# A change to a kernel

A Trainium2 kernel in raw Bass. Each change is traced through the code before it is run; then its result is given, and at the end why.

## The inputs

From the reference program:

~~~python
kernel_name = 'mk_flamingo_gated_d1_seqx_r4_2e12b6'
~~~

The reference program's inputs, by name, type and shape:

~~~text
x: float32 [2, 512, 256]
ctx_1024: float32 [2, 1024, 256]
mask_BxSxS2_bk1: bool [2, 512, 1024]
g_xattn: float32 [1]
g_ffn: float32 [1]
L0_xattn_Wq: float32 [256, 1024]
L0_xattn_Wk: float32 [256, 1024]
L0_xattn_Wv: float32 [256, 1024]
L0_xattn_Wo: float32 [1024, 256]
L0_xattn_bo: float32 [256]
L0_ffn_Wg: float32 [256, 8]
L0_ffn_bg: float32 [8]
L0_ffn_W1: float32 [8, 256, 256]
L0_ffn_b1: float32 [8, 256]
L0_ffn_W2: float32 [8, 256, 256]
L0_ffn_b2: float32 [8, 256]
~~~

## The kernel

This version passes the check below. Parts that the changes do not touch are left out, as marked.

~~~python
from contextlib import ExitStack
import math
import concourse.bass as bass
from concourse import mybir
ALU = mybir.AluOpType
ACT = mybir.ActivationFunctionType
AX = mybir.AxisListType
F32 = mybir.dt.float32
BF16 = mybir.dt.bfloat16
I32 = mybir.dt.int32
U8 = mybir.dt.uint8
U16 = mybir.dt.uint16
P = 128
EPS = 1e-5
class Visit:
    def __init__(self, sem, kind):
# ... lines 17 to 22 left out
        self.v_ps = sem(f"v_ps_{kind}")
        self.v_act = sem(f"v_act_{kind}")
        self.v_dve = sem(f"v_dve_{kind}")
# ... lines 26 to 34 left out
        self.o_ready = sem(f"o_ready_{kind}")
# ... lines 36 to 57 left out
        self.earlier = part("earlier", [P, qt, e])
# ... lines 59 to 64 left out
def flamingo_kernel(nc, x, ctx_in, mask, g_xattn, g_ffn, wq, wk, wv, wo, bo, wg, bg, w1, b1, w2, b2, out):
    B, N, D = x.shape
    S = ctx_in.shape[1]
    INNER = wq.shape[1]
    DH = 64
    H = INNER // DH
    E, _, I = w1.shape
    SCALE = DH ** -0.5
    BIG = 3.3e38
    LARGEST = 3.4e38
    DC = D // P
# ... lines 76 to 79 left out
    CK = 256
    KT = CK // P
    NC = S // CK
    KB = 64
    NB = S // KB
    WB = 3
    WK = WB * KB
# ... lines 87 to 99 left out
    with ExitStack() as stack:
        def sb(name, shape, dt=F32):
            return stack.enter_context(nc.sbuf_tensor(name, shape, dt))
        def sem(name):
            return stack.enter_context(nc.semaphore(name))
# ... lines 105 to 120 left out
        before = sb("before", [P, P])
# ... lines 122 to 155 left out
        ctxT = sb("ctxT", [P, DC, CK])
        k_sb = sb("k_sb", [P, M, CK])
        v_sb = sb("v_sb", [P, KT, INNER])
        maskneg = sb("maskneg", [P, QT, CK], BF16)
        probs = sb("probs", [P, PB, 2, 2, CK])
        pT = sb("pT", [P, 2, 2, KT, CK])
        xn = pT[:].rearrange("p a h k n -> p (a h k n)").rearrange("p (t d) -> p t d", d=D)
# ... lines 163 to 201 left out
        bank = [s_bank[0][:, 0], s_bank[0][:, 1], s_bank[1][:, 0], s_bank[1][:, 1]] + [b[:] for b in one_bank]
        s_x = [sem(f"s_x{b}") for b in range(B)]
        s_wq = sem("s_wq")
        s_mask = [sem(f"s_mask{b}") for b in range(B)]
        s_wk = sem("s_wk")
        s_wv = sem("s_wv")
        s_small = sem("s_small")
        ident_ready = sem("ident_ready")
        pool_step = sem("pool_step")
        route_const = sem("route_const")
        var_ready = sem("var_ready")
        std_ready = sem("std_ready")
        ln_ready = sem("ln_ready")
        dve_step = sem("dve_step")
        pro_ps = sem("pro_ps")
        pro_act = sem("pro_act")
        pro_dve = sem("pro_dve")
        visit_part = sem("visit_part")
        visit_ps = sem("visit_ps")
        visit_ready = sem("visit_ready")
        gate_ready = sem("gate_ready")
        xb_ready = sem("xb_ready")
        s_first_ctx = [sem(f"s_first_ctx{b}") for b in range(B)]
        visits_listed = sem("visits_listed")
        first = Visit(sem, "first")
        later = Visit(sem, "later")
        visit_done = sem("visit_done")
        merge_arg = sem("merge_arg")
        merge_exp = sem("merge_exp")
        merge_step = sem("merge_step")
        merge_w = sem("merge_w")
        merge_ps = sem("merge_ps")
        merged = sem("merged")
        attn_done = sem("attn_done")
        s_wo = sem("s_wo")
        s_w1 = sem("s_w1")
        s_w2 = sem("s_w2")
        q_ps = sem("q_ps")
        q_act = sem("q_act")
        q_dve = sem("q_dve")
        wo_ready = sem("wo_ready")
        x2_ready = sem("x2_ready")
        xn2_ready = sem("xn2_ready")
        xt2_ps = sem("xt2_ps")
        xt2_sb = sem("xt2_sb")
        logit_ps = sem("logit_ps")
        count_ready = sem("count_ready")
        rank_ps = sem("rank_ps")
        place_ready = sem("place_ready")
        table_ready = sem("table_ready")
        s_empty = sem("s_empty")
        s_b1 = sem("s_b1")
        s_b2 = sem("s_b2")
        b1_ps = sem("b1_ps")
        b1_ready = sem("b1_ready")
        rank_taken = sem("rank_taken")
        s_sorted = sem("s_sorted")
        over_ready = sem("over_ready")
        over_listed = sem("over_listed")
        experts = [Experts(sem, name, loads) for name, loads in (("first", 1), ("second", E), ("over", 1))]
# ... lines 262 to 270 stand in the diff
        def k_dst(u):
            return k_sb[:, 2 * u - 2:2 * u, :].rearrange("p m k -> p (m k)"), bank[u % 4]
        def v_dst(v):
            half = INNER // 512
            return v_sb[:, v // half, (v % half) * 512:(v % half + 1) * 512], bank[4 + v]
        WIDE = P
        wide_keys = (slice(0, WIDE), slice(WK - WIDE, WK))
        left_keys = (slice(WIDE, WK), slice(0, KB))
        def window_probs(u):
            return probs[:, u % PB].rearrange("p i h k -> p (i h k)")[:, 0:4 * WK]
        def window_part(u, i, h):
            return window_probs(u)[:, (2 * i + h) * WK:(2 * i + h + 1) * WK]
# ... lines 283 to 289 stand in the diff
        @block.sync
        def _(sp):
            def load_x(b):
                sp.dma_start(x_sb[:, b * QT:(b + 1) * QT, :],
                             x[b].rearrange("(q p) d -> p q d", p=P)).then_inc(s_x[b], 16)
            def load_mask(b):
                sp.dma_start(mask_sb[:, b * QT:(b + 1) * QT, :],
                             mask[b].rearrange("(q p) k -> p q k", p=P)).then_inc(s_mask[b], 16)
            load_x(0)
            sp.dma_start(wq_sb[:], wq.rearrange("(c p) n -> p c n", p=P)).then_inc(s_wq, 16)
            load_mask(0)
            for b in range(1, B):
                load_x(b)
                load_mask(b)
            sp.dma_start(wk_sb[:], wk.rearrange("(c p) n -> p c n", p=P)).then_inc(s_wk, 16)
            sp.dma_start(wv_sb[:], wv.rearrange("(c p) n -> p c n", p=P)).then_inc(s_wv, 16)
            done = sp.alloc_register("sp_done")
            sp.reg_mov(done, 0)
            left = sp.alloc_register("sp_left")
            chunk = sp.alloc_register("sp_chunk")
            def load_ctx(b, slot, c):
                return sp.dma_start(ctx_sb[:, slot], ctx_in[b, bass.ds(c * CK, CK), :].rearrange("(t p) d -> p t d", p=P))
            def load_first_ctx():
                sp.wait_ge(visits_listed, 1)
                for b in range(B):
                    load_ctx(b, b, sp.value_load(visit[0:1, b, 1:2], min_val=0, max_val=NC - 1)).then_inc(s_first_ctx[b], 16)
            def load_window_ctx():
                for b in range(B):
                    w = sp.value_load(window[0:1, b:b + 1], min_val=0, max_val=NB - WB)
                    sp.dma_start(ctx_sb[:, b, 0, :], ctx_in[b, bass.ds(w * KB, WIDE), :]).then_inc(s_first_ctx[b], 16)
                    sp.dma_start(ctx_sb[0:KB, b, 1, :], ctx_in[b, bass.ds(w * KB + WIDE, KB), :])\
                        .then_inc(s_first_ctx[b], 16)
            chunk_rows = sorted_rows.rearrange("(e k p) r -> p e k r", e=E, p=P)
            def load_w2():
                sp.dma_start(w2_sb, w2.rearrange("e (c p) d -> p e c d", p=P)).then_inc(s_w2, 16)
            def read_rows(g, i, a, z):
                sp.dma_start(srow[g][:, a:z, :], chunk_rows[:, a:z, g, :]).then_inc(experts[g].s_rows[i], 16)
            def later_chunks(b):
                sp.reg_mov(left, sp.value_load(visit[0:1, b, 0:1], min_val=1, max_val=NC))
                sp.reg_add(left, left, -1)
                sp.wait_ge(first.ctxT_ps, b + 1)
                with sp.Fori(0, NC - 1) as i:
                    with sp.If(sp.snap(left) > 0):
                        n = sp.snap(done)
                        c = sp.value_load(visit[0:1, b, bass.ds(i + 2, 1)], min_val=0, max_val=NC - 1)
                        sp.wait_ge(later.ctxT_ps, n + 1)
                        load_ctx(b, b, c).then_inc(later.s_ctx, 16)
                        sp.reg_add(done, done, 1)
                        sp.reg_add(left, left, -1)
                    with sp.Else():
                        sp.nop()
            def rest(later_too):
                if later_too:
                    load_first_ctx()
                else:
                    load_window_ctx()
                sp.dma_start(wo_sb[:], wo.rearrange("(m p) d -> p m d", p=P)).then_inc(s_wo, 16)
# ... lines 347 to 367 left out
                    if e >= 2:
                        sp.wait_ge(experts[1].s_rows[e - 2], 16)
                    read_rows(1, e, e, e + 1)
                sp.wait_ge(over_ready, 1)
                with sp.If(sp.value_load(over_any[0:1, 0:1], min_val=0, max_val=1) > 0):
                    sp.wait_ge(over_listed, 1)
                    used = sp.value_load(over_used[0:1, 0:1], min_val=0, max_val=NV)
                    for k in range(NV):
                        with sp.If(used > k):
                            if k > 0:
                                sp.wait_ge(experts[2].s_rows[0], 16 * k)
                            sp.reg_mov(chunk, sp.value_load(over_chunk[0:1, k:k + 1], min_val=0, max_val=E * CH - 1))
                            c = sp.snap(chunk, min_val=0, max_val=E * CH - 1)
                            sp.dma_start(srow[2][:, k, :], sorted_rows[bass.ds(c * P, P), :])\
                                .then_inc(experts[2].s_rows[0], 16)
                        with sp.Else():
                            sp.nop()
                with sp.Else():
                    sp.nop()
                for e in range(E - 2, E):
                    sp.wait_ge(experts[1].s_rows[e], 16)
            sp.wait_ge(visit_ready, 1)
            with sp.If(sp.value_load(one_each[0:1, 0:1], min_val=0, max_val=1) > 0):
                rest(False)
            with sp.Else():
                rest(True)
        @block.gpsimd
        def _(pool):
            nc.gpsimd.memset(ident[:], 0.0).then_inc(pool_step, 1)
            nc.gpsimd.memset(eps[:], EPS).then_inc(ident_ready, 1)
            nc.gpsimd.memset(ones[:], 1.0).then_inc(ident_ready, 1)
            for e in range(E):
                nc.gpsimd.memset(first_w[:, e:e + 1], float(E - e)).then_inc(ident_ready, 1)
            pool.wait_ge(pool_step, 1)
            nc.gpsimd.affine_select(out=ident[:], in_=ident[:], compare_op=ALU.not_equal, fill=1.0, base=0,
                                    pattern=[[-1, P]], channel_multiplier=1).then_inc(ident_ready, 1)
            nc.gpsimd.iota(rows[:, :, TOKEN:RW].rearrange("p t o -> p (t o)").bitcast(I32), pattern=[[P, TT]], base=0,
                           channel_multiplier=1)
            nc.gpsimd.iota(tile_start[:], pattern=[[P, STEPS]], base=2 * P, channel_multiplier=0,
                           allow_small_or_imprecise_dtypes=True)
            nc.gpsimd.iota(chunk_row[:], pattern=[[CH * P, E]], base=0, channel_multiplier=0,
                           allow_small_or_imprecise_dtypes=True)
            nc.gpsimd.iota(tile_second[:], pattern=[[1, NV]], base=2, channel_multiplier=0,
                           allow_small_or_imprecise_dtypes=True)
            nc.gpsimd.iota(tile_no[:], pattern=[[1, NV]], base=0, channel_multiplier=0,
                           allow_small_or_imprecise_dtypes=True)
            nc.gpsimd.iota(block_no[:], pattern=[[1, NB]], base=0, channel_multiplier=0,
                           allow_small_or_imprecise_dtypes=True)
            nc.gpsimd.iota(block_left[:], pattern=[[1, NB]], base=-NB, channel_multiplier=0,
                           allow_small_or_imprecise_dtypes=True)
            nc.gpsimd.iota(e_before[:], pattern=[[-1, E], [1, E]], base=0, channel_multiplier=0,
                           allow_small_or_imprecise_dtypes=True)
            nc.gpsimd.memset(before[:], 1.0).then_inc(pool_step, 1)
            pool.wait_ge(pool_step, 2)
            nc.gpsimd.tensor_scalar(e_before[:], e_before[:], 0.0, None, ALU.is_lt)
            nc.gpsimd.affine_select(out=before[:], in_=before[:], compare_op=ALU.is_gt, fill=0.0, base=0,
# ... lines 424 to 429 stand in the diff
            pool.wait_ge(pool_step, 3)
            nc.gpsimd.tensor_tensor(x_sb, x_sb, bo_sb[:].unsqueeze(1).broadcast_to([P, TT, D]),
                                    ALU.add).then_inc(xb_ready, 1)
            done = pool.alloc_register("pool_done")
            pool.reg_mov(done, 0)
            left = pool.alloc_register("pool_left")
            def scatter(tt):
                nc.gpsimd.indirect_dma_start(out=sorted_rows, in_=rows[:, tt, :], in_offset=None,
                                             out_offset=bass.IndirectOffsetOnAxis(
                                                 ap=routes[tt // QT].place[:, tt % QT:tt % QT + 1], axis=0))\
                    .then_inc(s_sorted, 16)
            def add_b2(g, p, e):
                pool.wait_ge(experts[g].sxn_ready, p + 1)
                nc.gpsimd.tensor_tensor(srow[g][:, p, 0:D], srow[g][:, p, 0:D], b2_sb[:, e, :], ALU.add)\
                    .then_inc(experts[g].b2_added, 1)
            out_rows = out.rearrange("b n d -> (b n) d")
            def put_out(g, p):
                pool.wait_ge(experts[g].y_taken, p + 1)
                nc.gpsimd.indirect_dma_start(out=out_rows, in_=srow[g][:, p, 0:D], in_offset=None,
                                             out_offset=bass.IndirectOffsetOnAxis(
                                                 ap=srow[g][:, p, TOKEN:RW].bitcast(I32), axis=0),
                                             bounds_check=T - 1, oob_is_err=False).then_inc(s_out, 16)
            def normalise(S, g, keys, also):
                for u in range(PER):
                    part = probs[:, u % PB].rearrange("p i h k -> p (i h k)")[:, 0:4 * keys]\
                        .rearrange("p (n k) -> p n k", n=4)
                    pool.wait_ge(S.r_col_ready, g + (u + 1))
                    nc.gpsimd.tensor_tensor(part, part, r_col[:, u % PB].rearrange("p i h -> p (i h)")
                                            .unsqueeze(2).broadcast_to([P, 4, keys]), ALU.mult).then_inc(S.pn_ready, 1)
                    also(u)
            def sort_first_batch(u):
                if u == 0:
                    pool.wait_ge(s_empty, 16 * CH)
                    pool.wait_ge(place_ready, 1)
                    for q in range(2):
                        scatter(q)
                elif u in (4, 6):
                    scatter(u // 2)
            def nothing(u):
                pass
            def later_visits(b):
                pool.reg_mov(left, pool.value_load(visit[0:1, b, 0:1], min_val=1, max_val=NC))
                pool.reg_add(left, left, -1)
                with pool.Fori(0, NC - 1):
                    with pool.If(pool.snap(left) > 0):
                        normalise(later, pool.snap(done) * PER, CK, nothing)
                        pool.reg_add(done, done, 1)
                        pool.reg_add(left, left, -1)
                    with pool.Else():
                        pool.nop()
            def rest(later_too):
                if later_too:
                    pool.wait_ge(visits_listed, 1)
                for b in range(B):
                    normalise(first, b * PER, CK if later_too else WK, nothing if b == 0 else sort_first_batch)
                    if later_too:
# ... lines 486 to 524 left out
        def _(act):
# ... lines 526 to 542 left out
            def take_xt2(tt):
                act.wait_ge(xt2_ps, tt + 1)
                nc.scalar.copy(xnT[:, :, tt * P:(tt + 1) * P],
                               xt2_bank(tt).rearrange("p (c n) -> p c n", c=DC)).then_inc(xt2_sb, 1)
            std1(0)
            act.wait_ge(pro_ps, 1)
            nc.scalar.copy(xnT[:, 0, 0:N], bank[4]).then_inc(pro_act, 1)
            done = act.alloc_register("act_done")
            act.reg_mov(done, 0)
            left = act.alloc_register("act_left")
            def take_q(b, m):
                act.wait_ge(q_ps, b * M + m + 1)
                nc.scalar.copy(q_sb[:, b, m, :], bank[m % 4]).then_inc(q_act, 1)
            def take_exp(S, g, u, sums, tiles=(0, 1)):
                m, j = u // 2, u % 2
                for i in tiles:
                    act.wait_ge(S.negm_ready, 4 * g + (4 * u + 2 * i + 2))
                    for h in range(2):
                        at = (slice(None), 2 * j + i, slice(2 * m + h, 2 * m + h + 1))
                        last = nc.scalar.activation(probs[:, u % PB, i, h, :], probs[:, u % PB, i, h, :], ACT.Exp,
                                                    bias=sums[0][at], scale=-1.0, accum_out=sums[1][at])
                if i == 1:
                    last.then_inc(S.probs_ready, 1)
            def take_pT(S, g, u):
                act.wait_ge(S.ptrans_ready, g * 2 + (2 * u + 1))
                if u >= 2:
                    act.wait_ge(S.o_ready, g + (u - 1))
                nc.scalar.copy(pT[:, u % 2, 0].rearrange("p t n -> p (t n)"), bank[4]).then_inc(S.pT_act, 1)
            def take_o(S, g, u, slot):
                act.wait_ge(S.o_ready, g + (u + 1))
                nc.scalar.copy(*o_dst(slot, u)).then_inc(S.o_act, 1)
            def take_ctxT(S, n):
                act.wait_ge(S.ctxT_ps, n + (2 if S is later else 1))
                nc.scalar.copy(ctxT[:].rearrange("p c k -> p (c k)"), bank[0]).then_inc(S.ctxT_ready, 1)
            def take_window_ctxT(b):
                act.wait_ge(first.ctxT_ps, b + 1)
                nc.scalar.copy(ctxT[:, :, 0:WK], bank[0].rearrange("p (c k) -> p c k", c=DC)[:, :, 0:WK])\
                    .then_inc(first.ctxT_ready, 1)
            def window_exp(b, u, tiles=(0, 1)):
                m, j = u // 2, u % 2
                for i in tiles:
                    act.wait_ge(first.negm_ready, 4 * b * PER + (4 * u + 2 * i + 2))
                    for h in range(2):
                        at = (slice(None), 2 * j + i, slice(2 * m + h, 2 * m + h + 1))
                        last = nc.scalar.activation(window_part(u, i, h), window_part(u, i, h), ACT.Exp,
                                                    bias=negm_run[at], scale=-1.0, accum_out=l_run[at])
                if i == 1:
                    last.then_inc(first.probs_ready, 1)
            def window_pT(b, u):
                act.wait_ge(first.ptrans_ready, b * 2 * PER + (2 * u + 2))
                if u >= 2:
                    act.wait_ge(first.o_ready, b * PER + (u - 1))
                nc.scalar.copy(pT[:, u % 2, 1, 0, :], bank[5][:, 0:2 * P]).then_inc(first.pT_act, 1)
            def attend_window(b, fill, also):
                for u in range(0, KU, 2):
                    act.wait_ge(first.k_ps, b * KU + (u + 1))
                    nc.scalar.copy(*window_k_dst(u + 1)).then_inc(first.k_act, 1)
                    also(f"k{u}")
# ... lines 601 to 607 stand in the diff
                    else:
                        fill(u + AHEAD - PER)
                    window_pT(b, u)
                    if u + AHEAD < PER:
                        window_exp(b, u + AHEAD, (1,))
                fill(2)
                fill(3)
            def attend(S, n, slot, sums, fill, also):
                g = n * PER
                for u in range(0, KU, 2):
                    act.wait_ge(S.k_ps, n * KU + (u + 1))
                    nc.scalar.copy(*k_dst(u + 1)).then_inc(S.k_act, 1)
                    also(f"k{u}")
                for u in range(AHEAD):
                    take_exp(S, g, u, sums)
                    act.wait_ge(S.v_ps, n * VU + (2 * u + 1))
                    nc.scalar.copy(*v_dst(V_ORDER[2 * u])).then_inc(S.v_act, 1)
                for u in range(PER):
                    if u + AHEAD < PER:
                        take_exp(S, g, u + AHEAD, sums, (0,))
                    else:
                        fill(u + AHEAD - PER)
                    take_pT(S, g, u)
                    if u + AHEAD < PER:
                        take_exp(S, g, u + AHEAD, sums, (1,))
                    if u >= 1 and u % 2 == 1:
                        take_o(S, g, u - 1, slot)
                fill(2)
                fill(3)
            def no_fill(k):
                pass
            def first_batch_xt2(where):
                if where == "k0":
                    take_xt2(QT - 1)
            for m in range(0, M, 2):
                take_q(0, m)
                if m == 0:
                    std1(1)
                    act.wait_ge(s_small, 16 * 5)
                    nc.scalar.activation(gate[:], gate_in[:], ACT.Tanh).then_inc(gate_ready, 1)
            def later_visits(b):
                act.reg_mov(left, act.value_load(visit[0:1, b, 0:1], min_val=1, max_val=NC))
                act.reg_add(left, left, -1)
                with act.Fori(0, NC - 1):
                    with act.If(act.snap(left) > 0):
                        n = act.snap(done)
                        take_ctxT(later, n)
                        attend(later, n, B, (negm, lsum), no_fill, no_fill)
                        act.wait_ge(merge_arg, n + 1)
                        nc.scalar.activation(w_old[:], w_old[:], ACT.Exp)
                        nc.scalar.activation(w_new[:], w_new[:], ACT.Exp).then_inc(merge_exp, 1)
                        act.reg_add(done, done, 1)
                        act.reg_add(left, left, -1)
                    with act.Else():
                        act.nop()
            def take_sxT(X, p):
# ... lines 664 to 666 left out
                nc.scalar.copy(sxT[:, p % 2, :], bank[p % 2][:, 0:D]).then_inc(X.sxT_ready, 1)
            def gelu(X, p, bias):
# ... lines 669 to 671 left out
                for ic in range(IC):
                    at = slice(ic * P, (ic + 1) * P)
# ... lines 674 to 677 left out
            def rest(later_too):
# ... lines 679 to 683 left out
                nc.scalar.copy(xnT[:, 0, N:T], bank[4]).then_inc(pro_act, 1)
                act.wait_ge(pro_ps, 4)
                nc.scalar.copy(xnT[:, 1, N:T], bank[5]).then_inc(pro_act, 1)
# ... lines 687 to 732 left out
                with act.If(act.value_load(over_any[0:1, 0:1], min_val=0, max_val=1) > 0):
                    act.wait_ge(over_listed, 1)
                    used = act.value_load(over_used[0:1, 0:1], min_val=0, max_val=NV)
                    for k in range(NV):
                        with act.If(used > k):
# ... lines 738 to 741 left out
                            nc.scalar.copy(h_sb[:, 0, :], bank[4][:, 0:I]).then_inc(experts[2].h_ready, 1)
# ... lines 743 to 759 left out
        def _(dve):
# ... lines 761 to 783 left out
            def any_visible(b):
                tiles_b = slice(b * QT, (b + 1) * QT)
# ... lines 786 to 939 left out
            def take_max(S, g, u, low, tiles=(0, 1)):
                m, j = u // 2, u % 2
                if tiles[0] == 0:
                    if u >= PB:
                        dve.wait_ge(S.ptrans_ready, g * 2 + 2 * (u - PB + 1))
                    dve.wait_ge(S.scores_ready, g + (u + 1))
                    if S is later:
                        nc.vector.memset(scored[:, u:u + 1], 0.0)
                for i in tiles:
                    q = 2 * j + i
                    for h in range(2):
                        nc.vector.tensor_tensor_reduce(probs[:, u % PB, i, h, :], s_bank[u % 2][:, h, i * CK:(i + 1) * CK],
                                                       maskneg[:, q, :], -SCALE, LARGEST, ALU.add, ALU.min,
                                                       low[:, q, 2 * m + h:2 * m + h + 1]).then_inc(S.negm_ready, 1)
            def take_sum(S, g, u, total):
                m, j = u // 2, u % 2
                dve.wait_ge(S.probs_ready, g + (u + 1))
                if u >= PB:
                    dve.wait_ge(S.pn_ready, g + (u - PB + 1))
                nc.vector.reciprocal(r_col[:, u % PB], total[:, 2 * j:2 * j + 2, 2 * m:2 * m + 2])\
                    .then_inc(S.r_col_ready, 1)
            def take_pT(S, g, u):
                dve.wait_ge(S.ptrans_ready, g * 2 + (2 * u + 2))
                if u >= 2:
                    dve.wait_ge(S.o_ready, g + (u - 1))
                nc.vector.tensor_copy(pT[:, u % 2, 1].rearrange("p t n -> p (t n)"), bank[5]).then_inc(S.pT_dve, 1)
            def take_o(S, g, u, slot):
                dve.wait_ge(S.o_ready, g + (u + 1))
                nc.vector.tensor_copy(*o_dst(slot, u)).then_inc(S.o_dve, 1)
            def window_max(b, u, tiles=(0, 1)):
                m, j = u // 2, u % 2
                if tiles[0] == 0:
                    if u >= PB:
                        dve.wait_ge(first.ptrans_ready, b * 2 * PER + 2 * (u - PB + 1))
                    dve.wait_ge(first.scores_ready, b * PER + (u + 1))
                for i in tiles:
                    q = 2 * j + i
                    for h in range(2):
                        nc.vector.tensor_tensor_reduce(window_part(u, i, h),
                                                       s_bank[u % 2][:, h, i * CK:i * CK + WK],
                                                       maskneg[:, q, 0:WK], -SCALE, LARGEST, ALU.add, ALU.min,
                                                       negm_run[:, q, 2 * m + h:2 * m + h + 1]).then_inc(first.negm_ready, 1)
            def window_pT(b, u):
                dve.wait_ge(first.ptrans_ready, b * 2 * PER + (2 * u + 1))
                if u >= 2:
                    dve.wait_ge(first.o_ready, b * PER + (u - 1))
                nc.vector.tensor_copy(pT[:, u % 2, 0].rearrange("p t n -> p (t n)"), bank[4]).then_inc(first.pT_dve, 1)
            def attend_window(b, w, fill, also):
                nc.vector.tensor_scalar(maskneg[:, :, 0:WK], mask_sb[:, b * QT:(b + 1) * QT, bass.ds(w * KB, WK)],
                                        -BIG, None, ALU.mult).then_inc(first.mask_ready, 1)
                for u in range(1, KU, 2):
                    dve.wait_ge(first.k_ps, b * KU + (u + 1))
                    nc.vector.tensor_copy(*window_k_dst(u + 1)).then_inc(first.k_dve, 1)
                dve.wait_ge(first.mask_ready, b + 1)
                also("k")
                for u in range(AHEAD):
                    window_max(b, u)
                    also(f"v{u}")
                    if u == 0:
# ... lines 999 to 1004 stand in the diff
                        window_max(b, ahead, (0,))
                        take_sum(first, b * PER, ahead - 1, l_run)
                        window_max(b, ahead, (1,))
                    else:
                        if ahead == PER:
                            take_sum(first, b * PER, PER - 1, l_run)
                        fill(ahead - PER)
                    window_pT(b, u)
                    if u >= 1:
                        take_o(first, b * PER, u - 1, b)
                    also(u)
                fill(2)
                take_o(first, b * PER, PER - 1, b)
                fill(3)
            def attend(S, n, b, slot, c, low, total, fill, also):
                g = n * PER
                nc.vector.tensor_scalar(maskneg[:], mask_sb[:, b * QT:(b + 1) * QT, bass.ds(c * CK, CK)],
                                        -BIG, None, ALU.mult).then_inc(S.mask_ready, 1)
                for u in range(1, KU, 2):
                    dve.wait_ge(S.k_ps, n * KU + (u + 1))
                    nc.vector.tensor_copy(*k_dst(u + 1)).then_inc(S.k_dve, 1)
                dve.wait_ge(S.mask_ready, n + 1)
                also("k")
                for u in range(AHEAD):
                    take_max(S, g, u, low)
                    also(f"v{u}")
                    dve.wait_ge(S.v_ps, n * VU + (2 * u + 2))
                    nc.vector.tensor_copy(*v_dst(V_ORDER[2 * u + 1])).then_inc(S.v_dve, 1)
                    if u < AHEAD - 1:
                        take_sum(S, g, u, total)
                for u in range(PER):
                    ahead = u + AHEAD
                    if ahead < PER:
                        take_max(S, g, ahead, low, (0,))
                        take_sum(S, g, ahead - 1, total)
                        take_max(S, g, ahead, low, (1,))
                    else:
                        if ahead == PER:
                            take_sum(S, g, PER - 1, total)
                        fill(ahead - PER)
                    take_pT(S, g, u)
                    if u >= 1 and u % 2 == 0:
                        take_o(S, g, u - 1, slot)
                    also(u)
                fill(2)
                take_o(S, g, PER - 1, slot)
                fill(3)
            def next_q(k):
                take_q(1, 2 * k + 1)
            def no_fill(k):
                pass
            def first_rows(chunks):
                dve.wait_ge(experts[0].s_rows[0], 16)
                for e in chunks:
                    norm_chunk(0, e)
            def first_rows_drain(k):
# ... lines 1061 to 1076 left out
            def later_visits(b):
                dve.reg_mov(left, dve.value_load(visit[0:1, b, 0:1], min_val=1, max_val=NC))
                dve.reg_add(left, left, -1)
                with dve.Fori(0, NC - 1) as i:
                    with dve.If(dve.snap(left) > 0):
# ... lines 1082 to 1101 left out
                        def widen(m):
                            for a, w in enumerate((w_old, w_new)):
                                last = nc.vector.tensor_copy(w_wide[:, m % 2, a], w[:, :, 2 * m:2 * m + 2]
                                                             .unsqueeze(3).broadcast_to([P, QT, 2, DH]))
# ... lines 1106 to 1189 left out
        def _(pe):
# ... lines 1191 to 1228 left out
            def tile_logits(tt):
                pe.wait_ge(xt2_sb, tt + 1)
                at = slice((tt % QT) * E, (tt % QT + 1) * E)
# ... lines 1232 to 1248 left out
                    if b == 0 and m == 0 and c == 1:
                        pe.wait_ge(pro_dve, 1)
                    last = nc.tensor.matmul(bank[m % 4], wq_sb[:, c, m * P:(m + 1) * P],
                                            xnT[:, c, b * N:(b + 1) * N], start=(c == 0), stop=(c == DC - 1))
                last.then_inc(q_ps, 1)
            def context(S, n, b):
                if S is first:
                    pe.wait_ge(s_first_ctx[b], 16)
                else:
                    pe.wait_ge(S.s_ctx, n * 16 + 16)
                pe.wait_ge(q_act, (b + 1) * KU - 1)
                for c in range(DC):
                    for t in range(KT):
                        last = nc.tensor.transpose(bank[0][:, c * CK + t * P:c * CK + (t + 1) * P],
                                                   ctx_sb[:, b, t, c * P:(c + 1) * P], ident[:])
                last.then_inc(S.ctxT_ps, 1)
            def window_context(b):
                pe.wait_ge(s_first_ctx[b], 32)
                pe.wait_ge(q_act, (b + 1) * KU - 1)
                for c in range(DC):
                    nc.tensor.transpose(bank[0][:, c * CK:c * CK + WIDE], ctx_sb[:, b, 0, c * P:(c + 1) * P], ident[:])
                    last = nc.tensor.transpose(bank[0][:, c * CK + WIDE:c * CK + WK], ctx_sb[0:KB, b, 1, c * P:(c + 1) * P],
                                               ident[0:KB, 0:KB])
                last.then_inc(first.ctxT_ps, 1)
            def attend_window(b, fill, also):
                g = b * PER
                def scores(u):
                    m, j = u // 2, u % 2
                    if u >= 2:
                        pe.wait_ge(first.negm_ready, 4 * g + 4 * (u - 1))
                    for i in range(2):
                        q = 2 * j + i
                        for h in range(2):
                            last = nc.tensor.matmul(s_bank[u % 2][:, h, i * CK:i * CK + WK],
                                                    q_sb[head_rows[h], b, m, q * P:(q + 1) * P],
                                                    k_sb[head_rows[h], m, 0:WK], start=True, stop=True)
                    last.then_inc(first.scores_ready, 1)
                def transposes(u):
                    pe.wait_ge(first.pn_ready, g + (u + 1))
                    if u >= 1:
                        pe.wait_ge(first.pT_act, g + u)
                        pe.wait_ge(first.pT_dve, g + u)
                    tiles = window_probs(u).rearrange("p (i t k) -> p i t k", i=2, t=3)
                    for i in range(2):
                        nc.tensor.transpose(bank[4][:, i * P:(i + 1) * P], tiles[:, i, 0], ident[:])
                        last = nc.tensor.transpose(bank[4][:, CK + i * P:CK + (i + 1) * P], tiles[:, i, 1], ident[:])
                    last.then_inc(first.ptrans_ready, 1)
                    for i in range(2):
                        last = nc.tensor.transpose(bank[5][:, i * P:(i + 1) * P], tiles[:, i, 2], ident[:])
                    last.then_inc(first.ptrans_ready, 1)
                def values(u):
                    m = u // 2
                    pe.wait_ge(first.pT_act, g + (u + 1))
                    pe.wait_ge(first.pT_dve, g + (u + 1))
                    if u >= 2:
                        pe.wait_ge(first.o_dve, g + u - 1)
                    to = bank[6 + u % 2]
# ... lines 1306 to 1315 stand in the diff
                        if v < 2:
                            last = nc.tensor.matmul(window_v_dst(v)[1], ctxT[:, c, wide_keys[v]], by_head[:, v],
# ... lines 1318 to 1324 stand in the diff
                pe.wait_ge(q_act, (b + 1) * KU)
                pe.wait_ge(q_dve, (b + 1) * KU)
                pe.wait_ge(first.ctxT_ready, b + 1)
                for u in range(1, 1 + KU):
                    for i in range(2):
                        m = 2 * u - 2 + i
                        for c in range(DC):
                            last = nc.tensor.matmul(bank[u % 4][:, i * CK:i * CK + WK],
                                                    wk_sb[:, c, m * P:(m + 1) * P], ctxT[:, c, 0:WK],
                                                    start=(c == 0), stop=(c == DC - 1))
                    last.then_inc(first.k_ps, 1)
                    also(f"k{u}")
                pe.wait_ge(s_wv, 16)
                pe.wait_ge(pro_act, 3)
                pe.wait_ge(b1_ready, 1)
                if b > 0:
                    pe.wait_ge(x2_ready, b * QT)
                project_v(0)
                pe.wait_ge(first.k_act, b * 2 + 2)
                pe.wait_ge(first.k_dve, b * 2 + 2)
                scores(0)
                also("v0")
                project_v(1)
                scores(1)
                project_v(2)
                also("v1")
                for u in range(PER):
                    if u + AHEAD < PER:
                        scores(u + AHEAD)
                    else:
# ... lines 1355 to 1361 stand in the diff
                fill(2)
                values(PER - 1)
                fill(3)
            def attend(S, n, b, fill, also):
                g = n * PER
                def scores(u):
                    m, j = u // 2, u % 2
                    if u >= 2:
                        pe.wait_ge(S.negm_ready, 4 * g + 4 * (u - 1))
                    for i in range(2):
                        q = 2 * j + i
                        for h in range(2):
                            last = nc.tensor.matmul(s_bank[u % 2][:, h, i * CK:(i + 1) * CK],
                                                    q_sb[head_rows[h], b, m, q * P:(q + 1) * P],
                                                    k_sb[head_rows[h], m, :], start=True, stop=True)
                    last.then_inc(S.scores_ready, 1)
                def transposes(u):
                    pe.wait_ge(S.pn_ready, g + (u + 1))
                    if u >= 1:
                        pe.wait_ge(S.pT_act, g + u)
                        pe.wait_ge(S.pT_dve, g + u)
                    for h in range(2):
                        for t in range(KT):
                            for i in range(2):
                                last = nc.tensor.transpose(bank[4 + h][:, t * CK + i * P:t * CK + (i + 1) * P],
                                                           probs[:, u % PB, i, h, t * P:(t + 1) * P], ident[:])
                        last.then_inc(S.ptrans_ready, 1)
                def values(u):
                    m = u // 2
                    pe.wait_ge(S.pT_act, g + (u + 1))
                    pe.wait_ge(S.pT_dve, g + (u + 1))
                    if u >= 2:
                        pe.wait_ge(S.o_dve if u % 2 else S.o_act, n * M + u // 2)
                    for t in range(KT):
                        for h in range(2):
                            last = nc.tensor.matmul(bank[6 + u % 2][h * DH:(h + 1) * DH, 0:CK],
                                                    v_sb[:, t, (2 * m + h) * DH:(2 * m + h + 1) * DH],
                                                    pT[:, u % 2, h, t, :], start=(t == 0), stop=(t == KT - 1))
                    last.then_inc(S.o_ready, 1)
                def project_v(v):
                    t, half = v // (INNER // 512), v % (INNER // 512)
                    for c in range(DC):
                        last = nc.tensor.matmul(bank[4 + v], ctxT[:, c, t * P:(t + 1) * P],
                                                wv_sb[:, c, half * 512:(half + 1) * 512],
                                                start=(c == 0), stop=(c == DC - 1))
                    last.then_inc(S.v_ps, 1)
                pe.wait_ge(s_wk, 16)
                pe.wait_ge(q_act, (b + 1) * KU)
                pe.wait_ge(q_dve, (b + 1) * KU)
                pe.wait_ge(S.ctxT_ready, n + 1)
                for u in range(1, 1 + KU):
                    for i in range(2):
                        m = 2 * u - 2 + i
                        for c in range(DC):
                            last = nc.tensor.matmul(bank[u % 4][:, i * CK:(i + 1) * CK],
                                                    wk_sb[:, c, m * P:(m + 1) * P], ctxT[:, c, :],
# ... lines 1418 to 1435 left out
                for u in range(PER):
# ... lines 1437 to 1440 left out
                    if u == 0:
                        pe.wait_ge(S.v_act, n * 2 + 2)
                        pe.wait_ge(S.v_dve, n * 2 + 2)
# ... lines 1444 to 1673 left out
~~~

## The check

Each version is built for the chip and then run in the instruction-level simulator with its race detector on. The run must end, and the outputs must be finite and agree with the reference within bounds. A version can fail by a data race, a semaphore race, a deadlock, NaN or inf, wrong values, a read of memory that it has not written, or a refusal by the build. The simulator fills memory that was never written with NaN and refuses most reads of bytes that still belong to an earlier tile.

## Change 1, to the kernel above

~~~diff
--- before.py
+++ after.py
@@ -262,9 +262,10 @@
         b2_ready = sem("b2_ready")
         empty_ready = sem("empty_ready")
         s_out = sem("s_out")
+        left_zero = sem("left_zero")
+        head_rows = [slice(r * DH, (r + 1) * DH) for r in range(2)]
         def hT_bank(p):
             return bank[2 + p % 2]
-        head_rows = [slice(r * DH, (r + 1) * DH) for r in range(2)]
         V_ORDER = (0, 2, 3, 1)
         def xt2_bank(tt):
             return bank[4][:, (tt % 2) * D:(tt % 2 + 1) * D]
@@ -283,7 +284,10 @@
         def window_k_dst(u):
             return k_sb[:, 2 * u - 2:2 * u, 0:WK], bank[u % 4].rearrange("p (m k) -> p m k", m=2)[:, :, 0:WK]
         def window_v_dst(v):
-            return (v_sb[:, 0, 0:512], v_sb[:, 0, 512:1024], v_sb[:, 1, 0:512])[v], bank[(4, 6, 7)[v]]
+            return v_sb[:, 0, v * 512:(v + 1) * 512], bank[(4, 6)[v]]
+        v_left = v_sb[:, 1, :].rearrange("p (m h d) -> p m h d", h=2, d=DH)
+        def left_v_dst(h):
+            return v_left[head_rows[h], :, h, :], bank[7][head_rows[h], :].rearrange("p (m d) -> p m d", d=DH)
         def o_dst(slot, u):
             return oT[:, slot, u // 2, (u % 2) * CK:(u % 2 + 1) * CK], bank[6 + u % 2][:, 0:CK]
         block = stack.enter_context(nc.Block())
@@ -424,6 +428,8 @@
                                     pattern=[[1, P]], channel_multiplier=-1).then_inc(route_const, 1)
             nc.gpsimd.memset(empty_row[:, 0:TOKEN], 0.0).then_inc(empty_ready, 1)
             nc.gpsimd.memset(empty_row[:, TOKEN:RW].bitcast(I32), NOWHERE).then_inc(empty_ready, 1)
+            for h in range(2):
+                nc.gpsimd.memset(v_left[head_rows[h], :, 1 - h, :], 0.0).then_inc(left_zero, 1)
             pool.wait_ge(gate_ready, 1)
             pool.wait_ge(ln_ready, TT)
             nc.gpsimd.tensor_scalar(bo_sb[:], bo_sb[:], gate[:, 0:1], None, ALU.mult).then_inc(pool_step, 1)
@@ -601,7 +607,7 @@
                 for u in range(AHEAD):
                     window_exp(b, u)
                     act.wait_ge(first.v_ps, b * 3 + (2 * u + 1))
-                    nc.scalar.copy(*window_v_dst(2 * u)).then_inc(first.v_act, 1)
+                    nc.scalar.copy(*(window_v_dst(0) if u == 0 else left_v_dst(0))).then_inc(first.v_act, 1)
                 for u in range(PER):
                     if u + AHEAD < PER:
                         window_exp(b, u + AHEAD, (0,))
@@ -999,6 +1005,9 @@
                         dve.wait_ge(first.v_ps, b * 3 + 2)
                         nc.vector.tensor_copy(*window_v_dst(1)).then_inc(first.v_dve, 1)
                         take_sum(first, b * PER, 0, l_run)
+                    else:
+                        dve.wait_ge(first.v_ps, b * 3 + 3)
+                        nc.vector.tensor_copy(*left_v_dst(1)).then_inc(first.v_dve, 1)
                 for u in range(PER):
                     ahead = u + AHEAD
                     if ahead < PER:
@@ -1306,10 +1315,8 @@
                     for h in range(2):
                         nc.tensor.matmul(to[head_rows[h], 0:CK], v_sb[:, 0, (h * M + m) * DH:(h * M + m + 1) * DH],
                                          pT[:, u % 2, h, 0, :], start=True, stop=False)
-                    for h in range(2):
-                        last = nc.tensor.matmul(to[head_rows[h], 0:CK], v_sb[head_rows[h], 1, m * DH:(m + 1) * DH],
-                                                pT[head_rows[h], u % 2, 0, 1, :], start=False, stop=True)
-                    last.then_inc(first.o_ready, 1)
+                    nc.tensor.matmul(to[:, 0:CK], v_sb[:, 1, m * P:(m + 1) * P], pT[:, u % 2, 0, 1, :], start=False, stop=True)\
+                        .then_inc(first.o_ready, 1)
                 def project_v(v):
                     for c in range(DC):
                         by_head = wv_sb[:, c, :].rearrange("p (m h d) -> p h m d", h=2, d=DH)
@@ -1318,7 +1325,7 @@
                                                     start=(c == 0), stop=(c == DC - 1))
                         else:
                             for h in range(2):
-                                last = nc.tensor.matmul(window_v_dst(v)[1][head_rows[h], :], ctxT[:, c, left_keys[h]],
+                                last = nc.tensor.matmul(bank[7][head_rows[h], :], ctxT[:, c, left_keys[h]],
                                                         by_head[:, h], start=(c == 0), stop=(c == DC - 1))
                     last.then_inc(first.v_ps, 1)
                 pe.wait_ge(s_wk, 16)
@@ -1355,7 +1362,8 @@
                         fill(u + AHEAD - PER)
                     if u == 0:
                         pe.wait_ge(first.v_act, b * 2 + 2)
-                        pe.wait_ge(first.v_dve, b + 1)
+                        pe.wait_ge(first.v_dve, b * 2 + 2)
+                        pe.wait_ge(left_zero, 2)
                     if u >= 1:
                         values(u - 1)
                     transposes(u)
~~~

### Trace

1. Hunks in order.
- Hunk 1: new semaphore `left_zero`; `head_rows` is defined a few lines earlier.
- Hunk 2: `window_v_dst` keeps v = 0, 1 (banks 4, 6). `v_left` views `v_sb[:, 1, :]` as [p, m, h, d]. `left_v_dst(h)` pairs the diagonal part of `v_left` with `bank[7][head_rows[h], :]`.
- Hunk 3: Pool memsets the off-diagonal parts of `v_left` to 0 and increments `left_zero` twice.
- Hunk 4: ACT's u = 1 copy becomes `left_v_dst(0)`.
- Hunk 5: DVE gains a copy `left_v_dst(1)` behind `first.v_ps >= b*3+3`, incrementing `first.v_dve`.
- Hunk 6: two K=64 matmuls in `values` become one K=128, M=128 matmul on `v_sb[:, 1, m*P:(m+1)*P]`.
- Hunk 7: `project_v(2)` names `bank[7]` directly.
- Hunk 8: the PE wait on `v_dve` becomes `b*2+2`, and `left_zero >= 2` is added.

2. Shapes. `window_v_dst` writes `v_sb[:, 0, 512:1024]`, so INNER = 1024 and H = 16. `(h*M+m)*DH` spans 1024 columns, so M = 8. `v_left` is [128, 8, 2, 64]. `left_v_dst(h)` gives a destination [64, 8, 64] and a source of 64 partitions × 512 fp32 seen as [64, 8, 64]. They match. Start partitions are 0 and 64, equal for source and destination. The memsets write SBUF only, which Pool may do. In hunk 7, `bank[7]` is what `bank[(4, 6, 7)[2]]` was.

3. Values. `by_head[:, h]` has columns ordered (m, d), so `bank[7][head_rows[h], m*64+d]` is V of head 2m+h at `left_keys[h]`. The new stationary operand for a given m has columns (h, d): rows 0-63 hold V of head 0 in columns 0-63 and zero in 64-127; rows 64-127 hold zero, then V of head 1. The moving operand `pT[:, u%2, 0, 1, :]` holds the middle transposed tile. In `window_probs` each i has 384 columns, head 0 then head 1. Tile t=1 is columns 128-255: head 0 keys 128-191, then head 1 keys 0-63. That equals `left_keys = (slice(WIDE, WK), slice(0, KB))`. Output partition h*64+d receives only head h's rows, the same sum as before. The cross terms multiply finite probabilities by exact zeros, so no NaN arises once the zeros are in place.

4. Written-bits. The two `start=True` matmuls write `to[0:64]` and `to[64:128]`. The Trainium skill's page "PSUM — Partial Sum Buffer" states that a first matmul clears bits only over the quadrants it writes, so h=1 leaves h=0's bits set. Both set columns 0:256, and the `start=False` matmul over all 128 partitions accumulates. `o_ready` still rises once per `values(u)`.

5. Counts. DVE increments `first.v_dve` at u = 0 and u = 1 (AHEAD = 2, since ACT's two increments meet `b*2+2`). After b=0 the value is 2, after b=1 it is 4; PE waits 2 and 4. `v_ps` reaches 3 per batch: ACT waits 1, 3 and DVE waits 2, 3 for b=0; 4, 6 and 5, 6 for b=1. `project_v(2)` depends on nothing from DVE beyond earlier waits, so no cycle forms. `left_zero` is reached before Pool's `gate_ready` wait and PE waits for the full 2. Each wait names the final count of its batch.

6. Do ACT and DVE collide in bank 7? Both wait on `v_ps >= b*3+3` and may read together, ACT partitions 0-63, DVE partitions 64-127. The same PSUM page states that two engines in different quadrants of one bank ran clean, and warns only of the same bank × quadrant. ACT covers quadrants 0-1, DVE quadrants 2-3, so no quadrant is shared. The next PE write to bank 7 is `values(1)`, which follows the u == 0 waits on `v_act` and `v_dve`; both reads have completed by then. `also("v1")` and `fill` are left out.

7. Are the memsets ordered against the window copies? Pool writes `v_left[head_rows[h], :, 1-h, :]`; ACT and DVE write `v_left[head_rows[h], :, h, :]`. On partitions 0-63 Pool writes columns m*128+64..127 and ACT writes m*128+0..63; on 64-127 the roles swap. The element sets interleave but are disjoint, so no order is needed. The PE read of the zeros sits behind `pe.wait_ge(left_zero, 2)`.

8. Do the zeros survive to b=1? In the window path only the diagonal copies write `v_sb[:, 1]`; `window_v_dst` writes `v_sb[:, 0]`. For b=1 the DVE copy overwrites bytes read by `values` of b=0; it waits `v_ps >= 6`, incremented on completion of a later matmul, and the skill's page "TensorE: Matmul & The Clock Gate" states that matmuls complete in program order. That closes the write-after-read. Whether `v_sb` is aliased by a name other than `v_left` is in left-out lines.

9. The other branch. The memsets run before the branch, on both paths. In `attend`, `v_dst(v)` writes `v_sb[:, 1, ...]` for v = 2, 3, overlapping the zeroed bytes, and PE there does not wait on `left_zero`. Is the write-after-write ordered? Pool's later `tensor_tensor(x_sb, ...).then_inc(xb_ready, 1)` and `normalise` follow the memsets, but the skill's page "GPSIMD Engine Reference" warns that consecutive Pool instructions form no barrier between cores; each core still serves its own 16 partitions in order, so completion of a later 128-partition instruction implies the memsets were served. The v copies in `attend` precede any `pn_ready` wait, so order would have to come through `xb_ready`, whose waiter is left out. Which branch runs depends on `one_each`, computed from the mask in left-out lines; the printed names and shapes of the inputs do not decide it. If the window branch runs, this overlap never executes. If the other runs, the memsets are early and the copies late, yet no printed wait orders them.

10. Neighbours on Pool: the preceding memsets write `empty_row`, the following instruction writes `bo_sb`; neither touches `v_sb`. On DVE the new copy sits after `also("v1")` and before `window_max(b, 2, (0,))`; the latter touches `probs`, `s_bank` and `negm_run`, not bank 7. The removed matmul pair carried no wait.

11. Weighing. No fault is certain on the printed lines. The possible ones are the unordered overlap of step 9, which needs the non-window branch and a missing left-out wait, and the shared bank 7 of step 6, closed by quadrants. The riskiest new access on the window path is the PE read of `v_sb[:, 1, m*P:(m+1)*P]`, written by three engines and closed by the waits on `first.v_act`, `first.v_dve >= b*2+2` and `left_zero >= 2`. The version is expected to pass, with a data race the likeliest failure otherwise.

Verdict before the run: it passes the check (chance of passing: 70 in 100).

### Result

The version failed with a data race.

~~~text
RaceCondition: Serialization hazard (Pool instruction with Q7 core 4 writing SBUF partitions 64-79 then Pool instruction with Q7 core 0 writing SBUF partitions 64-79): the earlier instruction is Pool instruction #30 and engine Pool is only synchronized with Pool instructions through #26 when the current instruction issues; two Q7 cores both reading, or both writing, the same 16 SBUF partitions at the same time can corrupt data and hang the Pool engine (seen on trn2 hardware). Make the Pool engine wait for the earlier instruction's completion before it issues the current one.
Earlier instruction:
I-818 :  PL Memset out=[dt.int32@empty_row_set+259:[[260, 128], [1, 1]]] mode=Const constant=1024  update:S[empty_ready]++1
Current instruction:
I-820 :  PL Memset out=[dt.float32@v_sb_set+132096:[[2048, 64], [128, 8], [1, 64]]] mode=Const constant=0  update:S[left_zero]++1
~~~

## Trying a fix

The message pairs Pool #30, the `NOWHERE` memset of `empty_row`, with the second memset that hunk 3 added. Offset 132096 is 64*2048 + 1024: partition 64 of `v_sb[:, 1]`, so h=1. Q7 cores count from an operand's start partition: core 4 serves partitions 64-79 in #30, core 0 in the new memset. Both may write there at once, although the bytes differ; Pool is synchronized only through #26. The later full-width `bo_sb` instruction would bring cores 4-7 back with no wait on `left_zero`. Either Pool must wait before and after, or another engine must write the zeros. DVE serves better: one move closes both sides, and after `v_ps >= 3` in the window branch it also removes step 9's overlap. Only batch 0 needs it.

~~~diff
--- before.py
+++ after.py
@@ -429,6 +429,4 @@
             nc.gpsimd.memset(empty_row[:, 0:TOKEN], 0.0).then_inc(empty_ready, 1)
             nc.gpsimd.memset(empty_row[:, TOKEN:RW].bitcast(I32), NOWHERE).then_inc(empty_ready, 1)
-            for h in range(2):
-                nc.gpsimd.memset(v_left[head_rows[h], :, 1 - h, :], 0.0).then_inc(left_zero, 1)
             pool.wait_ge(gate_ready, 1)
             pool.wait_ge(ln_ready, TT)
@@ -1008,4 +1006,7 @@
                     else:
                         dve.wait_ge(first.v_ps, b * 3 + 3)
+                        if b == 0:
+                            for h in range(2):
+                                nc.vector.memset(v_left[head_rows[h], :, 1 - h, :], 0.0).then_inc(left_zero, 1)
                         nc.vector.tensor_copy(*left_v_dst(1)).then_inc(first.v_dve, 1)
                 for u in range(PER):
~~~

No Pool instruction starts at partition 64 for these zeros any more, so the reported pair is gone. DVE raises `left_zero` to 2 in batch 0, and PE's waits for 2 hold in both batches. The memsets are disjoint from both diagonal copies, and nothing DVE waits for comes after PE's `left_zero` wait, so no cycle forms. The remaining risk is a second fault hidden by the first, such as the shared reads of bank 7 or an alias in left-out lines. Chance of passing: 84 in 100.

The patched version passed the check.

The pass confirms that moving both memsets to DVE cures the fault; the patched version was not run on a chip. The zeros can no longer be written during Pool's prologue. "Either Pool must wait before and after, or another engine" is too narrow: a Pool operand spanning all 128 partitions keeps its cores in place. "nothing DVE waits for comes after" holds only up to DVE's `left_zero` increments; later `o_ready` waits do.

## Why change 1 failed

The rule comes from the message: two Q7 cores must not both read, or both write, the same 16 partitions at once, whatever tensors they name, so disjoint bytes do not help. Before the change the printed Pool compute operands around this place all started at partition 0, so each core kept its own partitions and took them in turn. The message reports corruption and hangs on trn2.

The trace in hindsight. Step 10 visited the right pair and closed it on bytes: "the preceding memsets write `empty_row` ... neither touches `v_sb`". It assumed that disjoint tensors need no order on Pool. Step 2 noted start partitions 0 and 64 only for the copies. Step 7 settled the same memsets against ACT and DVE, but not against Pool's own neighbours.

Step 9 has "each core still serves its own 16 partitions in order", but "its own 16 partitions" does not hold for a memset that starts at partition 64. The order that step 9 drew needs only that each core takes its instructions in turn and that all eight finish a later one, which the message does not contradict. Step 11's "No fault is certain on the printed lines" falls with step 10, and so does its list of the possible faults, which leaves out the Pool pair. The counts of step 5 hold, but its "Each wait names the final count of its batch" is too wide: the `v_ps` waits for 1, 2, 4 and 5 name earlier counts.

Step 9's possible overlap is gone in the patched version, whose memsets are issued only in the window branch. Which branch ran rests on left-out lines and is not shown, so the pass alone does not show that the DVE memsets were executed; the Pool memsets, which stood before the branch, are gone either way.

To carry over. When a change adds a Pool compute instruction, count the Q7 cores from each operand's start partition. Take the Pool instructions before it whose completion Pool has neither waited for, directly or through another engine, nor drained, and those after it that Pool issues before such a wait or drain for the new one. Check whether in any of them a different core reads partitions that the new one reads, or writes partitions that it writes, whatever tensor is named.
